# A change to a kernel

A Trainium2 kernel in Tile. Each change is traced through the code before it is run; then its result is given, and at the end why.

## The inputs

The reference program's inputs, by name, type and shape:

~~~text
x: float32 [8, 100, 512]
ctx_1024: float32 [8, 722, 512]
mask_BxS2_bk0: bool [8, 722]
L0_ffn_gate: float32 [512, 16]
L0_ffn_W1: float32 [16, 512, 1024]
L0_ffn_b1: float32 [16, 1024]
L0_ffn_W2: float32 [16, 1024, 512]
L0_ffn_b2: float32 [16, 512]
L1_xattn_ln_x_g: float32 [512]
L1_xattn_ln_x_b: float32 [512]
L1_xattn_ln_l_g: float32 [512]
L1_xattn_ln_l_b: float32 [512]
L1_xattn_q_gamma: float32 [64]
L1_xattn_k_gamma: float32 [64]
L1_xattn_W_q: float32 [512, 512]
L1_xattn_W_kv: float32 [512, 1024]
L1_xattn_W_out: float32 [512, 512]
L1_xattn_b_out: float32 [512]
L1_ffn_Wg: float32 [4, 512]
L1_ffn_bg: float32 [4]
L1_ffn_Wi: float32 [2048, 512]
L1_ffn_Wo: float32 [512, 2048]
L1_ffn_A: float32 [4, 4, 512]
L1_ffn_B: float32 [4, 2048, 4]
~~~

## The kernel

This version passes the check below. Parts that the changes do not touch are left out, as marked.

~~~python
from contextlib import ExitStack
import concourse.bass as bass
import concourse.tile as tile
from concourse import mybir
from concourse.bass import ds
from concourse.masks import make_identity
from concourse._compat import with_exitstack
F32 = mybir.dt.float32
U8 = mybir.dt.uint8
I32 = mybir.dt.int32
AF = mybir.ActivationFunctionType
ALU = mybir.AluOpType
AX = mybir.AxisListType
PSUM = bass.MemoryType.PSUM
P = 128
B, S, D = 8, 100, 512
S2 = 722
NTOK = B * S
NT = 7
NPAD = NT * P
DC = D // P
NE, HID = 16, 1024
HC = HID // P
TOPK = 3
CAPS = (256, 224) + (192,) * 5 + (160,) * 5 + (128,) * 4
BASES = tuple(sum(CAPS[:s]) for s in range(NE))
NROW, CMAX = sum(CAPS), CAPS[0]
NH, DH = 8, 64
NPAIR = NH // 2
KEYS = S2 + S
MW = (S2 + 3) // 4
KG = ((0, 4), (4, 7))
FE, FF, FTOPK = 4, 2048, 2
FC = FF // P
EPS = 1e-5
BIG = 1e30
FMAX = 3.4028234663852886e38
RC = 6
RLAST = S2 - (RC - 1) * P
KP, KC = 128, 7
KLAST = KEYS - (KC - 1) * KP
NCH, CW = 15, 49
LANES = NCH + 1
LAG = NCH - 1
NSTEP = S + LAG
GW = CW * (NCH + 1)
PIECES = (0, 17, 34, 51, 68, 85, 102, NSTEP)
JC = 4
def rows_of(c):
    return P if c < RC - 1 else RLAST
def key_rows(c):
    return KP if c < KC - 1 else KLAST
def tok_rows(t):
    return P if t < NT - 1 else NTOK - (NT - 1) * P
# ... lines 55 to 81 left out
):
    nc = tc.nc
    const = ctx.enter_context(tc.tile_pool(name="const", bufs=1))
    state = ctx.enter_context(tc.tile_pool(name="state", bufs=1))
    small = ctx.enter_context(tc.tile_pool(name="small", bufs=4))
    dist_d = tc.dram_tile([B, NSTEP + LANES - 1, GW], F32, name="dist_d")
    step_d = tc.dram_tile([NSTEP + LANES * B, B * GW], F32, name="step_d")
# ... lines 89 to 92 left out
    ident = const.tile([P, P], F32, name="ident")
    make_identity(nc, ident)
    ones = const.tile([P, P], F32, name="ones")
    nc.gpsimd.memset(ones, 1.0)
    lncol = const.tile([P, 4, DC], F32, name="lncol")
    nc.sync.dma_start(out=lncol, in_=ln_cols)
    gcol = const.tile([P, 2], F32, name="gcol")
    nc.sync.dma_start(out=gcol, in_=gamma_cols)
    qgs = const.tile([P, 1], F32, name="qgs")
    nc.vector.tensor_scalar_mul(qgs, gcol[:, 0:1], DH ** -0.5)
    X = state.tile([P, NT, D], F32, name="X")
# ... lines 104 to 107 left out
    def row_stats(rows, cnt, pool, tag):
        mv = pool.tile([P, cnt, 2], F32, tag=f"mv{tag}", name=f"mv{tag}")
        if any(r.shape[0] < P for r in rows):
            nc.gpsimd.memset(mv, 1.0)
        for i, r in enumerate(rows):
            n = r.shape[0]
            st = pool.tile([P, 6], F32, tag=f"st{tag}", name=f"st{tag}")
            nc.vector.bn_stats(st[:n], r)
            nc.vector.bn_aggr(mv[:n, i, :], st[:n])
        rstd = pool.tile([P, cnt], F32, tag=f"rs{tag}", name=f"rs{tag}")
# ... lines 118 to 120 left out
        shift = pool.tile([P, cnt], F32, tag=f"sh{tag}", name=f"sh{tag}")
        nc.vector.scalar_tensor_tensor(shift, mv[:, :, 0], -1.0, rstd, ALU.mult, ALU.mult)
        return rstd, shift
    def token_norm(work, psum, dst, scale=None, again=False):
        rstd, shift = row_stats([X[:, t, :] for t in range(NT)], NT, small, "t")
        if again:
            z = work.tile([P, NT, D], F32, tag="z", name="z", bufs=1)
            for t in range(NT):
                nc.scalar.activation(
                    z[:, t, :], X[:, t, :], AF.Identity, bias=shift[:, t : t + 1], scale=rstd[:, t : t + 1]
                )
            src = z
            rstd, shift = row_stats([z[:, t, :] for t in range(NT)], NT, small, "t")
        else:
            src = X
        for t in range(NT):
            xh = work.tile([P, D], F32, tag="xh", name="xh")
            nc.vector.tensor_scalar(
                xh, src[:, t, :], rstd[:, t : t + 1], shift[:, t : t + 1], ALU.mult, ALU.add
            )
            pt = psum.tile([P, D], F32, tag="mm", name="pt")
            for dc in range(DC):
                nc.tensor.transpose(pt[:, dc * P : (dc + 1) * P], xh[:, dc * P : (dc + 1) * P], ident)
            ptv = pt.rearrange("p (c n) -> p c n", c=DC)
            cols = ds(t * P, P)
            if again:
                for dc in range(DC):
                    nc.scalar.activation(
                        dst[:, dc, cols], ptv[:, dc, :], AF.Identity,
                        bias=lncol[:, 3, dc : dc + 1], scale=lncol[:, 2, dc : dc + 1],
                    )
            elif scale is None:
                nc.scalar.copy(dst[:, :, cols], ptv)
            else:
                nc.scalar.mul(dst[:, :, cols], ptv, scale)
    def softmax_rows(lg, ne, pool):
        mx = pool.tile([P, NT], F32, tag="smx", name="smx")
        nc.vector.tensor_reduce(mx, lg, AX.X, ALU.max)
        nc.vector.tensor_tensor(lg, lg, mx.unsqueeze(2).to_broadcast([P, NT, ne]), ALU.subtract)
        nc.scalar.activation(lg, lg, AF.Exp)
        sm = pool.tile([P, NT], F32, tag="ssm", name="ssm")
        nc.vector.tensor_reduce(sm, lg, AX.X, ALU.add)
        nc.vector.reciprocal(sm, sm)
        nc.vector.tensor_tensor(lg, lg, sm.unsqueeze(2).to_broadcast([P, NT, ne]), ALU.mult)
    def keep_topk(sc, ne, k, pool):
        tri = pool.tile([P, ne, ne], F32, tag="tri", name="tri")
# ... lines 167 to 173 left out
        ahead = pool.tile([P, NT, ne, ne], F32, tag="ahead", name="ahead")
        same = pool.tile([P, NT, ne, ne], F32, tag="same", name="same")
# ... lines 176 to 179 left out
        rank = pool.tile([P, NT, ne], F32, tag="rank", name="rank")
        nc.vector.tensor_reduce(rank, ahead, AX.X, ALU.add)
        nc.vector.scalar_tensor_tensor(sc, rank, float(k) - 0.5, sc, ALU.is_lt, ALU.mult)
    kv_scope = ctx.enter_context(ExitStack())
    kvw = kv_scope.enter_context(tc.tile_pool(name="kvw", bufs=1, side="right"))
    kps = kv_scope.enter_context(tc.tile_pool(name="kvpsum", bufs=4, space=PSUM, side="right"))
    wc = kvw.tile([P, DC, 2 * D], F32, name="wc")
    kbias = kvw.tile([P, D], F32, name="kbias")
    crstd = kvw.tile([P, B, RC], F32, name="crstd")
    far = const.tile([P, GW], F32, name="far")
    nc.gpsimd.memset(far, BIG)
    for r0, r1 in ((0, LAG), (LAG + S, NSTEP + LANES - 1)):
        nc.sync.dma_start(
            out=dist_d[:, r0:r1, :].rearrange("b r w -> r b w"), in_=far[: r1 - r0].unsqueeze(1).to_broadcast([r1 - r0, B, GW])
        )
    wave = ctx.enter_context(ExitStack())
    wv = wave.enter_context(tc.tile_pool(name="wave", bufs=1))
    dist = wv.tile([P, NSTEP, CW], F32, name="dist")
    C = wv.tile([P, NSTEP + 1, CW + 1], F32, name="C")
    with tc.tile_pool(name="dwork", bufs=2, side="right") as dw, tc.tile_pool(name="dpsum", bufs=4, space=PSUM) as dps:
        xm2 = dw.tile([P, DC, NPAD], F32, name="xm2", bufs=1)
        token_norm(dw, dps, xm2, scale=-2.0)
        pb = dps.tile([P, D], F32, tag="mm", name="pb")
        for dc in range(DC):
            xsq = dw.tile([P, NTOK], F32, tag="xsq", name="xsq")
# ... lines 205 to 210 left out
        bb = dw.tile([S, B], F32, name="bb", bufs=1)
        nc.vector.tensor_copy(bb, pb[:S, :B])
        dds = [dw.tile([S, GW], F32, name=f"dd{i}", bufs=1) for i in range(2)]
        for dd in dds:
            nc.gpsimd.memset(dd, BIG)
        def skewed(b):
            nc.scalar.dma_start(
                out=dist[b * LANES : (b + 1) * LANES],
                in_=bass.AP(
                    dist_d.tensor, dist_d.offset + b * (NSTEP + LANES - 1) * GW + NCH * CW,
                    [[GW - CW, LANES], [GW, NSTEP], [1, CW]],
                ),
            )
        for b in range(B):
            ct = dw.tile([P, DC, S2], F32, tag="ct", name="ct", bufs=4)
            nc.sync.dma_start(out=ct, in_=context_t[b].rearrange("(c p) i -> p c i", p=P))
            csq = dw.tile([P, DC, S2], F32, tag="csq", name="csq")
# ... lines 228 to 230 left out
            pd = [dps.tile([P, D], F32, tag="mm", name="pd") for _ in range(2)]
# ... lines 232 to 246 left out
            nc.scalar.dma_start(out=dist_d[b, LAG : LAG + S, :], in_=dd)
            if b > 0:
                skewed(b - 1)
        skewed(B - 1)
    zero = const.tile([P, D], F32, name="zero")
# ... lines 252 to 257 left out
    kvp = kv_scope.enter_context(tc.tile_pool(name="kv", bufs=2, side="right"))
    path = state.tile([B, S + 1], F32, name="path")
    vbias = state.tile([P, D], F32, name="vbias")
    vcol = state.tile([P, DC], F32, name="vcol")
    with tc.tile_pool(name="align", bufs=2) as al:
        two_i = al.tile([P, CW], F32, name="two_i", bufs=1)
        nc.gpsimd.iota(two_i, pattern=[[2, CW]], base=0, channel_multiplier=0, allow_small_or_imprecise_dtypes=True)
        two_i1 = al.tile([B, S2], F32, name="two_i1", bufs=1)
        nc.gpsimd.iota(two_i1, pattern=[[2, S2]], base=1, channel_multiplier=0, allow_small_or_imprecise_dtypes=True)
        lane = al.tile([P, B, LANES], F32, name="lane", bufs=1)
# ... lines 268 to 272 left out
        base = al.tile([P, 3], F32, name="base", bufs=1)
# ... lines 274 to 283 left out
        inner = al.tile([P, PIECES[1], CW], F32, name="inner", bufs=1)
        nc.gpsimd.memset(inner, 1.0)
        nc.gpsimd.memset(inner[:, :, 0:1], 0.0)
        def codes(s0, s1):
            sh = [P, s1 - s0, CW]
            up, diag, left = C[:, s0 + 1 : s1 + 1, 0:CW], C[:, s0:s1, 0:CW], C[:, s0:s1, 1 : CW + 1]
            u = al.tile(sh, F32, tag="u", name="u")
            v = al.tile(sh, F32, tag="v", name="v", bufs=1)
# ... lines 292 to 301 left out
        def over(k):
            return [i - i % LANES + min(i % LANES + k, LANES - 1) for i in range(32)]
        piece = 0
        for s in range(NSTEP):
            nc.vector.stream_shuffle(C[:, s + 1, 0:1], C[:, s, CW : CW + 1], over(1))
            best = al.tile([P, CW], F32, tag="best", name="best")
# ... lines 308 to 314 left out
        LEAD = LANES // 2
        last = al.tile([P, 2, LEAD + NSTEP], F32, name="last", bufs=1)
        moved = al.tile([P, LEAD + NSTEP], F32, name="moved", bufs=1)
# ... lines 318 to 328 left out
        for s0, s1 in zip(PIECES[-2::-1], PIECES[:0:-1]):
            F = C[:, s0 + 1 : s1 + 1, :]
# ... lines 331 to 335 left out
            nc.sync.dma_start(
                out=bass.AP(
                    step_d.tensor, step_d.offset + s0 * B * GW + B * GW - CW,
                    [[B * GW - CW, P], [B * GW, s1 - s0], [1, CW]],
                ),
                in_=dist[:, s0:s1, :],
            )
        nc.gpsimd.memset(path[:, S : S + 1], float(2 * (S2 - 1) + 1))
        third = al.tile([B, JC, S2], F32, name="third", bufs=1)
        rows = [t.rearrange("p s i -> p (s i)")[:B, : JC * S2].rearrange("p (j i) -> p j i", j=JC) for t in (C, dist)]
        rows.append(third)
        for n, j in enumerate(range(S - JC, -1, -JC)):
            scol = rows[(n + 2) % 3]
            nc.sync.dma_start(
                out=scol,
                in_=bass.AP(
                    step_d.tensor, step_d.offset + (LAG + j) * B * GW + (B - 1) * GW + CW,
                    [[LANES * B * GW - GW, B], [B * GW, JC], [1, S2]],
                ),
            )
            for i in range(JC - 1, -1, -1):
                junk = al.tile([B, S2], F32, tag="junk", name="junk", bufs=1)
                nc.vector.scalar_tensor_tensor(
                    junk, two_i1, path[:, j + i + 1 : j + i + 2], scol[:, i, :], ALU.is_le, ALU.mult,
                    accum_out=path[:, j + i : j + i + 1],
                )
    wave.close()
    with tc.tile_pool(name="sums", bufs=2) as sp, tc.tile_pool(name="spsum", bufs=4, space=PSUM) as sps:
        sel = sp.tile([B, B, P], F32, name="sel", bufs=1)
        nc.vector.tensor_copy(sel, ident[:B, :B].unsqueeze(2).to_broadcast([B, B, P]))
        pf = [sps.tile([P, D], F32, tag="mm", name="pf") for _ in range(2)]
# ... lines 367 to 372 left out
        fb = sp.tile([P, B, S + 1], F32, name="fb", bufs=1)
# ... lines 374 to 378 left out
        key = sp.tile([P, RC], F32, name="key", bufs=1)
# ... lines 380 to 382 left out
        on = sp.tile([P, RC, B, S], F32, name="on", bufs=1)
        for c in range(RC):
            below = sp.tile([P, B, S], F32, tag="below", name="below", bufs=1)
# ... lines 386 to 389 left out
        E = sp.tile([P, NT, D], F32, name="E", bufs=1)
        for b in range(B):
            cr = sp.tile([P, RC, D], F32, tag="cr2", name="cr2", bufs=3)
# ... lines 393 to 396 left out
            pe = sps.tile([P, D], F32, tag="mm", name="pe")
# ... lines 398 to 400 left out
            er = sp.tile([S, D], F32, tag="er", name="er")
# ... lines 402 to 411 left out
    xpool = ctx.enter_context(tc.tile_pool(name="xpool", bufs=1))
    xT = xpool.tile([P, DC, NPAD], F32, name="xT")
    def ranks(sc, ne, pool):
        other = sc.unsqueeze(2).to_broadcast([P, NT, ne, ne])
        own = sc.unsqueeze(3).to_broadcast([P, NT, ne, ne])
        ahead = pool.tile([P, NT, ne, ne], F32, tag="ahead", name="ahead")
        same = pool.tile([P, NT, ne, ne], F32, tag="same", name="same")
        nc.vector.tensor_tensor(ahead, other, own, ALU.is_gt)
        nc.vector.tensor_tensor(same, other, own, ALU.is_equal)
        nc.vector.tensor_tensor(same, same, tri.unsqueeze(1).to_broadcast([P, NT, ne, ne]), ALU.mult)
        nc.vector.tensor_tensor(ahead, ahead, same, ALU.add)
        rank = pool.tile([P, NT, ne], F32, tag="rank", name="rank")
        nc.vector.tensor_reduce(rank, ahead, AX.X, ALU.add)
        return rank
    halves = ((0, 4), (4, NT))
    with tc.tile_pool(name="moeg", bufs=1) as mg:
        xh = mg.tile([P, NT, D], F32, name="xh")
        b2r = mg.tile([NE, D], F32, name="b2r")
        nc.sync.dma_start(out=b2r, in_=b2)
        g = mg.tile([P, NT, NE], F32, name="g")
        gov = mg.tile([P, NT, NE], F32, name="gov")
        gk = mg.tile([P, NT, TOPK], F32, name="gk")
        seen = mg.tile([P, NT, TOPK], I32, name="seen")
        order = mg.tile([P, NE], I32, name="order")
        spill = mg.tile([P, 1], I32, name="spill")
        with tc.tile_pool(name="route", bufs=1) as mr, tc.tile_pool(name="rpsum", bufs=2, space=PSUM) as rps:
            wgate = mr.tile([P, DC, NE], F32, name="wgate")
            nc.sync.dma_start(out=wgate, in_=gate.rearrange("(c p) e -> p c e", p=P))
            tri = mr.tile([P, NE, NE], F32, name="tri")
# ... lines 441 to 445 left out
            before = mr.tile([P, P], F32, name="before")
# ... lines 447 to 451 left out
            real = mr.tile([P, NT], F32, name="real")
# ... lines 453 to 457 left out
            num = mr.tile([P, NE], F32, name="num")
            nc.gpsimd.iota(num, pattern=[[1, NE]], base=0, channel_multiplier=0, allow_small_or_imprecise_dtypes=True)
            spare = mr.tile([P, NT, TOPK], F32, name="spare")
# ... lines 461 to 464 left out
            caps = mr.tile([P, 2, NE], F32, name="caps")
# ... lines 466 to 469 left out
            pl = rps.tile([P, D], F32, tag="pl", name="pl", bufs=1)
            for t in range(NT):
# ... lines 472 to 474 left out
                pt = rps.tile([P, D], F32, tag="mm", name="pt")
# ... lines 476 to 487 left out
            chosen = mr.tile([P, NT, NE], F32, name="chosen")
# ... lines 489 to 491 left out
            upto = mr.tile([P, NT + 1, NE], F32, name="upto")
# ... lines 493 to 495 left out
            pw = rps.tile([P, D], F32, tag="mm", name="pw")
# ... lines 497 to 502 left out
            nth = mr.tile([P, NT + 1, NE], F32, name="nth")
# ... lines 504 to 507 left out
            ea = mr.tile([P, NE, NE], F32, name="ea")
            eb = mr.tile([P, NE, NE], F32, name="eb")
# ... lines 510 to 513 left out
            slot = mr.tile([P, NE], F32, name="slot")
# ... lines 515 to 519 left out
            eat = mr.tile([P, NE, NE], F32, name="eat")
# ... lines 521 to 525 left out
            orderf = mr.tile([P, NE], F32, name="orderf")
            nc.vector.tensor_reduce(orderf, eat, AX.X, ALU.add)
            nc.vector.tensor_copy(order, orderf)
            mine = mr.tile([P, 2, NE], F32, name="mine")
# ... lines 530 to 532 left out
            left = mr.tile([P, NE], F32, name="left")
            nc.vector.tensor_tensor(left, count, mine[:, 0, :], ALU.subtract)
            nc.vector.tensor_scalar_max(left, left, 0.0)
            spillf = mr.tile([P, 1], F32, name="spillf")
            nc.vector.tensor_reduce(spillf, left, AX.X, ALU.add)
            nc.vector.tensor_copy(spill, spillf)
            fits = mr.tile([P, NT, NE], F32, name="fits")
# ... lines 540 to 542 left out
            at = mr.tile([P, NT, NE], F32, name="at")
# ... lines 544 to 547 left out
            pick = mr.tile([P, NT, TOPK, NE], F32, name="pick")
# ... lines 549 to 551 left out
            placed = mr.tile([P, NT, TOPK], F32, name="placed")
            nc.vector.tensor_reduce(placed, pick, AX.X, ALU.add)
            part = mr.tile(wide, F32, name="part")
            nc.vector.tensor_tensor(part, pick, at.unsqueeze(2).to_broadcast(wide), ALU.mult)
            row = mr.tile([P, NT, TOPK], F32, name="row")
            nc.vector.tensor_reduce(row, part, AX.X, ALU.add)
            miss = mr.tile([P, NT, TOPK], F32, name="miss")
            nc.vector.tensor_scalar(miss, placed, -1.0, 1.0, ALU.mult, ALU.add)
            gone = mr.tile([P, NT, TOPK], F32, name="gone")
            nc.vector.tensor_tensor(gone, miss, spare, ALU.mult)
            nc.vector.tensor_tensor(gone, gone, row, ALU.add)
            sent = mr.tile([P, NT, TOPK], I32, name="sent")
# ... lines 564 to 578 left out
            gs = small.tile([P, NT], F32, tag="gs", name="gs")
# ... lines 580 to 587 left out
            gT = mr.tile([NE, NPAD], F32, name="gT")
            for t in range(NT):
                pg = rps.tile([P, D], F32, tag="mm", name="pg")
                nc.tensor.transpose(pg[:NE, :P], g[:, t, :], ident)
                nc.scalar.copy(gT[:, t * P : (t + 1) * P], pg[:NE, :P])
            for t in range(NT):
                n = tok_rows(t)
                po = rps.tile([P, D], F32, tag="mm", name="po")
# ... lines 596 to 598 left out
        mean = kvw.tile([P, P], F32, name="mean")
        nc.gpsimd.memset(mean, 1.0 / D)
        for half, dst in ((0, kbias), (1, vbias)):
            pb = kps.tile([P, D], F32, tag="mm", name="kvb")
# ... lines 603 to 608 left out
        pb = kps.tile([P, D], F32, tag="mm", name="kvc")
# ... lines 610 to 618 left out
        cm = kvw.tile([P, 2 * D], F32, name="cm")
        for half in range(2):
            pb = kps.tile([P, D], F32, tag="mm", name="kvm")
# ... lines 622 to 628 left out
        eps = kvw.tile([P, 1], F32, name="eps")
        nc.gpsimd.memset(eps, EPS)
        nc.gpsimd.memset(crstd, 1.0)
        minus = kvw.tile([P, 3 * NH], F32, name="minus")
        nc.gpsimd.memset(minus, -1.0)
        def invert(a, w):
            y, e = w[:, 0, :], w[:, 1, :]
            nc.gpsimd.tensor_tensor(y, a, minus[:, : a.shape[1]], ALU.pow)
            nc.gpsimd.tensor_tensor(e, a, y, ALU.mult)
            nc.gpsimd.tensor_scalar(e, e, -1.0, 2.0, ALU.mult, ALU.add)
            nc.gpsimd.tensor_tensor(a, y, e, ALU.mult)
        def deviations(b):
            tot = kvp.tile([P, 2, RC], F32, tag="tot", name="tot")
            cw = kvp.tile([P, RC, D], F32, tag="cr", name="cr", bufs=1)
            nc.gpsimd.dma_start(
                out=cw[:, : RC - 1, :], in_=context[b, : (RC - 1) * P, :].rearrange("(c p) d -> p c d", p=P)
            )
            nc.gpsimd.dma_start(out=cw[:RLAST, RC - 1, :], in_=context[b, (RC - 1) * P :, :])
            for c in range(RC):
                n = rows_of(c)
                cr = cw[:, c, :]
                junk = kvp.tile([P, D], F32, tag="crj", name="crj", bufs=1)
                nc.scalar.activation(junk[:n], cr[:n], AF.Identity, accum_out=tot[:n, 0, c : c + 1])
                nc.gpsimd.tensor_scalar(tot[:n, 0, c : c + 1], tot[:n, 0, c : c + 1], -1.0 / D, 0.0, ALU.mult, ALU.add)
                nc.scalar.activation(
                    junk[:n], cr[:n], AF.Square, bias=tot[:n, 0, c : c + 1], accum_out=tot[:n, 1, c : c + 1]
                )
                nc.scalar.activation(
                    crstd[:n, b, c : c + 1], tot[:n, 1, c : c + 1], AF.Sqrt, bias=eps[:n], scale=1.0 / D
                )
            invert(crstd[:, b, :], kvp.tile([P, 2, RC], F32, tag="inv", name="inv"))
        def products(b, ct, c0):
            k = kvp.tile([P, 3, D], F32, tag="k", name="k")
            vr = kvp.tile([P, 3, D], F32, tag="vr", name="vr")
            sq = kvp.tile([P, 3, NH, DH], F32, tag="sq", name="sq", bufs=1)
            for c in range(c0, c0 + 3):
                rs = crstd[:, b, c : c + 1]
                pk = kps.tile([P, D], F32, tag="mm", name="pk")
                pv = kps.tile([P, D], F32, tag="mm", name="pv")
                for ps, lo in ((pk, 0), (pv, D)):
                    for dc in range(DC):
                        nc.tensor.matmul(
                            ps, ct[:, dc, c * P : (c + 1) * P], wc[:, dc, lo : lo + D], start=dc == 0, stop=dc == DC - 1
                        )
                kc = k[:, c - c0, :]
                nc.scalar.mul(kc, pk, rs)
                nc.gpsimd.tensor_tensor(kc, kc, kbias, ALU.add)
                sc = sq[:, c - c0]
                nc.scalar.activation(sc, kc.rearrange("p (h d) -> p h d", h=NH), AF.Square)
                for w in (32, 16, 8):
                    nc.gpsimd.tensor_tensor(sc[:, :, :w], sc[:, :, :w], sc[:, :, w : 2 * w], ALU.add)
                nc.scalar.mul(vr[:, c - c0, :], pv, rs)
            full = 3 if c0 == 0 else 2
            nc.scalar.dma_start(
                out=v_d[b, c0 * P : (c0 + full) * P, :].rearrange("(c p) d -> p c d", p=P), in_=vr[:, :full, :]
            )
            if c0 > 0:
                for r0, r1 in ((0, RLAST // 16 * 16), (RLAST // 16 * 16, RLAST)):
                    nc.scalar.dma_start(out=v_d[b, (RC - 1) * P + r0 : (RC - 1) * P + r1, :], in_=vr[r0:r1, 2, :])
            rk = small.tile([P, 3, NH], F32, tag="rk", name="rk")
            for w in (4, 2):
                nc.gpsimd.tensor_tensor(sq[:, :, :, :w], sq[:, :, :, :w], sq[:, :, :, w : 2 * w], ALU.add)
            nc.gpsimd.tensor_tensor(rk, sq[:, :, :, 0], sq[:, :, :, 1], ALU.add)
            nc.scalar.activation(rk, rk, AF.Sqrt, scale=1.0 / DH)
            nc.gpsimd.tensor_scalar_max(rk, rk, 1e-8)
            invert(rk.rearrange("p c h -> p (c h)"), kvp.tile([P, 2, 3 * NH], F32, tag="invk", name="invk"))
            return b, c0, k, rk
        def keys(b, c0, k, rk):
            kt = kvp.tile([P, NPAIR, 3 * P], F32, tag="kt", name="kt", bufs=1)
            for c in range(3):
                kh = k[:, c, :].rearrange("p (h d) -> p h d", h=NH)
                nc.gpsimd.tensor_tensor(kh, kh, rk[:, c, :].unsqueeze(2).to_broadcast([P, NH, DH]), ALU.mult)
                ptk = kps.tile([P, D], F32, tag="mm", name="ptk")
                ptv = ptk.rearrange("p (c n) -> p c n", c=NPAIR)
                for hp in range(NPAIR):
                    nc.tensor.transpose(ptv[:, hp, :], k[:, c, hp * P : (hp + 1) * P], ident)
                nc.scalar.activation(kt[:, :, c * P : (c + 1) * P], ptv, AF.Copy, scale=gcol[:, 1:2])
            w = min(S2 - c0 * P, 3 * P)
            nc.scalar.dma_start(out=k_d[b, :, :, c0 * P : c0 * P + w], in_=kt[:, :, :w])
        behind = None
        for b in range(B):
            deviations(b)
            ct = kvp.tile([P, DC, RC * P], F32, tag="ctk", name="ctk")
# ... lines 712 to 720 left out
        with tc.tile_pool(name="moew", bufs=2) as mw, tc.tile_pool(name="moeh", bufs=2) as mh, tc.tile_pool(
            name="mpsum", bufs=2, space=PSUM
        ) as mps:
            for s in range(NE):
# ... lines 725 to 727 left out
                xr = mh.tile([P, 2, D], F32, tag="xr", name="xr", bufs=3)
                for i, (r, n) in enumerate(parts):
                    nc.sync.dma_start(out=xr[:n, i, :], in_=xs_d[base + r : base + r + n, :])
                b1t = mh.tile([P, HC], F32, tag="b1t", name="b1t")
                nc.sync.dma_start(out=b1t, in_=b1[ds(e, 1)].rearrange("o p c -> (o p) c"))
                w1t = mw.tile([P, DC, HID], F32, tag="w1", name="w1t")
                nc.sync.dma_start(out=w1t, in_=w1[ds(e, 1)].rearrange("o (c p) h -> p (o c) h", p=P))
                w2t = mw.tile([P, HC, D], F32, tag="w2", name="w2t")
                nc.sync.dma_start(out=w2t, in_=w2[ds(e, 1)].rearrange("o (c p) d -> p (o c) d", p=P))
                px = mps.tile([P, DC, CMAX], F32, tag="px", name="px", bufs=1)
# ... lines 738 to 740 left out
                xe = mh.tile([P, DC, CMAX], F32, tag="xe", name="xe")
                nc.vector.tensor_copy(xe[:, :, :cap], px[:, :, :cap])
                hT = mh.tile([P, HC, CMAX], F32, tag="hT", name="hT")
                for hc in range(HC):
                    ph = mps.tile([P, D], F32, tag="ph", name="ph")
# ... lines 746 to 751 left out
                yT = mh.tile([P, DC, CMAX], F32, tag="yT", name="yT")
                for dh in range(2):
                    py = mps.tile([P, 2, CMAX], F32, tag="py", name="py2")
# ... lines 755 to 761 left out
                yr = mh.tile([P, 2, D], F32, tag="yr", name="yr")
                for i, (r, n) in enumerate(parts):
                    pr = mps.tile([P, D], F32, tag="pr", name="pyr")
# ... lines 765 to 768 left out
            for t in range(NT):
                n = tok_rows(t)
                for k in range(TOPK):
                    back = mh.tile([P, D], F32, tag="back", name="back", bufs=4)
# ... lines 773 to 780 left out
        with tc.If(some > 0):
            with tc.tile_pool(name="spw", bufs=1) as mw, tc.tile_pool(name="sph", bufs=2) as mh, tc.tile_pool(
                name="sppsum", bufs=4, space=PSUM
            ) as mps:
                with tc.For_i(0, NE, 1) as e:
                    b1t = mh.tile([P, HC], F32, tag="b1t", name="sb1t")
                    nc.sync.dma_start(out=b1t, in_=b1[ds(e, 1)].rearrange("o p c -> (o p) c"))
                    w1t = mw.tile([P, DC, HID], F32, tag="w1", name="sw1t")
                    nc.sync.dma_start(out=w1t, in_=w1[ds(e, 1)].rearrange("o (c p) h -> p (o c) h", p=P))
                    w2t = mw.tile([P, HC, D], F32, tag="w2", name="sw2t")
                    nc.sync.dma_start(out=w2t, in_=w2[ds(e, 1)].rearrange("o (c p) d -> p (o c) d", p=P))
                    for t0, t1 in halves:
                        lo, hi = t0 * P, min(t1 * P, NTOK)
                        hT = mh.tile([P, HC, D], F32, tag="hT", name="shT", bufs=1)
                        for hc in range(HC):
                            ph = mps.tile([P, D], F32, tag="mm", name="sph_", bufs=4)
# ... lines 797 to 804 left out
                        for t in range(t0, t1):
                            n = tok_rows(t)
                            po = mps.tile([P, D], F32, tag="po", name="spo", bufs=4)
# ... lines 808 to 815 left out
    with tc.tile_pool(name="attnw", bufs=1) as aw:
        wo = aw.tile([P, DC, D], F32, name="wo")
        bo = aw.tile([P, D], F32, name="bo")
        wkv = aw.tile([P, DC, 2 * D], F32, name="wkv")
        qt = aw.tile([P, NPAIR, NTOK], F32, name="qt")
        oT = aw.tile([P, DC, NTOK], F32, name="oT")
        with tc.tile_pool(name="qkv", bufs=2) as qp, tc.tile_pool(name="qpsum", bufs=4, space=PSUM) as qps:
            wq = qp.tile([P, DC, D], F32, name="wq", bufs=1)
# ... lines 824 to 828 left out
            pbo = qps.tile([P, D], F32, tag="mm", name="pbo")
# ... lines 830 to 837 left out
            for b in range(B):
                cols = ds(b * S, S)
                pq = qps.tile([P, D], F32, tag="mm", name="pq")
                pk = qps.tile([P, D], F32, tag="mm", name="apk")
                pv = qps.tile([P, D], F32, tag="mm", name="apv")
# ... lines 843 to 845 left out
                vr = qp.tile([S, D], F32, tag="avr", name="avr")
                nc.vector.tensor_tensor(vr, pv[:S], vbias[:S], ALU.subtract)
                nc.sync.dma_start(out=v_d[b, S2:, :], in_=vr)
                rq = small.tile([S, 2, NH], F32, tag="rq", name="rq")
                for i, ps in enumerate((pq, pk)):
                    sq = qp.tile([S, D], F32, tag="asq", name="asq")
# ... lines 852 to 856 left out
                for i, ps in enumerate((pq, pk)):
                    qn = qp.tile([S, D], F32, tag="qn", name="qn")
# ... lines 859 to 862 left out
                    pt = qps.tile([P, D], F32, tag="tr", name="apt")
# ... lines 864 to 868 left out
                    else:
                        kl = qp.tile([P, NPAIR, S], F32, tag="kl", name="kl")
                        nc.scalar.activation(kl, ptv[:, :, :S], AF.Copy, scale=gcol[:, 1:2])
                        nc.sync.dma_start(out=k_d[b, :, :, S2:], in_=kl)
        with tc.tile_pool(name="attn", bufs=2) as at, tc.tile_pool(name="apsum", bufs=2, space=PSUM) as aps:
            sel = at.tile([P, NH, KP], F32, name="sel", bufs=1)
            nc.vector.tensor_copy(sel, ident[:, :NH].unsqueeze(2).to_broadcast([P, NH, KP]))
            nc.vector.tensor_copy(sel[DH:], ident[DH:, DH : DH + NH].unsqueeze(2).to_broadcast([DH, NH, KP]))
            mt = at.tile([KP, B, 2], I32, name="mt", bufs=1)
            nc.sync.dma_start(out=mt, in_=mask_t.rearrange("p (b w) -> p b w", b=B))
            mk = at.tile([KP, B, 8], F32, name="mk", bufs=1)
# ... lines 880 to 883 left out
            neg = at.tile([S, 2, P], F32, name="neg", bufs=1)
            nc.gpsimd.memset(neg, 0.0)
            def load(b):
                kt = at.tile([P, NPAIR, KEYS], F32, tag="akt", name="akt", bufs=3)
                nc.sync.dma_start(out=kt, in_=k_d[b])
                mw = at.tile([S, MW], I32, tag="mw", name="mw")
                nc.sync.dma_start(out=mw, in_=mask[b].partition_broadcast(S))
                mb = at.tile([S, KEYS], F32, tag="mb", name="mb")
                nc.gpsimd.memset(mb[:, S2:], 0.0)
                nc.vector.tensor_scalar(mb[:, :S2], mw.bitcast(U8)[:, :S2], -1.0, FMAX, ALU.add, ALU.mult)
                va = at.tile([KP, KC, D], F32, tag="va", name="va")
# ... lines 895 to 899 left out
                mx = small.tile([S, 2, NH], F32, tag="mx", name="mx")
                return dict(b=b, kt=kt, mb=mb, va=va, mx=mx)
            def maxima(st, hp, half):
                b, lo, hi = st["b"], *((0, D), (D, KEYS))[half]
                ps = [aps.tile([P, D], F32, tag="sc", name="psc") for _ in range(2)]
# ... lines 905 to 910 left out
                for i in range(2):
                    junk = at.tile([S, D], F32, tag="junk", name="junk")
# ... lines 913 to 917 left out
            def negated(st):
                row = neg[:, st["b"] % 2, :]
                for c0 in (0, DH):
                    nc.vector.tensor_tensor(row[:, c0 : c0 + NH], st["mx"][:, 0, :], st["mx"][:, 1, :], ALU.max)
                nc.vector.tensor_scalar_mul(row, row, -1.0)
                pn = aps.tile([P, D], F32, tag="tr", name="pn", bufs=1)
                nc.tensor.transpose(pn[:, :S], row, ident[:S, :S])
                st["neg"] = at.tile([P, S], F32, tag="negt", name="negt")
                nc.vector.tensor_copy(st["neg"], pn[:, :S])
            def weights(st, hp, c0, c1):
                b, nk = st["b"], c1 - c0
                ps = aps.tile([P, 2, D], F32, tag="st", name="pst")
# ... lines 930 to 943 left out
                et = at.tile([KP, 4, 2, S], F32, tag="et", name="et", bufs=4)
# ... lines 945 to 951 left out
            def sums(st, hp, c0, c1, et):
                if hp == 0 and c0 == 0:
                    st["po"] = aps.tile([P, NPAIR, S], F32, tag="po", name="apo", bufs=1)
                    st["ws"] = at.tile([P, NPAIR, 2, S], F32, tag="ws", name="ws")
# ... lines 956 to 964 left out
                if c0 == 0:
                    st["two"] = at.tile([P, 2, 2, S], F32, tag="two", name="two")
                    nc.gpsimd.tensor_tensor(st["two"], et[:, 0:2], et[:, 2:4], ALU.add)
# ... lines 968 to 972 left out
            def finish(st):
                pw = aps.tile([P, D], F32, tag="tr", name="pws", bufs=1)
                for i in range(2):
                    nc.tensor.matmul(
                        pw[i * DH : (i + 1) * DH, : NPAIR * S].rearrange("p (c n) -> p c n", c=NPAIR), ones[:, :DH],
                        st["ws"][:, :, i, :], start=True, stop=True,
                    )
                rs = at.tile([P, NPAIR, S], F32, tag="rs", name="rs", bufs=1)
                nc.vector.reciprocal(rs, pw[:, : NPAIR * S].rearrange("p (c n) -> p c n", c=NPAIR))
                nc.vector.tensor_tensor(oT[:, :, st["b"] * S : (st["b"] + 1) * S], st["po"], rs, ALU.mult)
            def project(t):
                n = tok_rows(t)
                py = aps.tile([P, D], F32, tag="tr", name="py", bufs=1)
                for dc in range(DC):
                    nc.tensor.matmul(
                        py[:n], oT[:, dc, t * P : t * P + n], wo[:, dc, :], start=dc == 0, stop=dc == DC - 1
                    )
                nc.vector.tensor_tensor(X[:n, t, :], X[:n, t, :], py[:n], ALU.add)
# ... lines 991 to 1017 left out
    with tc.tile_pool(name="ffn", bufs=1) as fp, tc.tile_pool(name="ffnt", bufs=3) as ft, tc.tile_pool(
        name="fpsum", bufs=2, space=PSUM
    ) as fps:
        wi = fp.tile([P, DC, FF], F32, name="wi")
        wot = fp.tile([P, FC, D], F32, name="wot")
# ... lines 1023 to 1028 left out
        wgt = fp.tile([P, DC, FE], F32, name="wgt")
        nc.gpsimd.dma_start(out=wgt, in_=wg_t.rearrange("(c p) e -> p c e", p=P))
        bgr = fp.tile([P, FE], F32, name="bgr")
        nc.gpsimd.dma_start(out=bgr, in_=bg.partition_broadcast(P))
        at_ = fp.tile([P, DC, P], F32, name="at_")
        nc.gpsimd.dma_start(out=at_, in_=a_t.rearrange("(c p) r -> p c r", p=P))
        bt = fp.tile([P, FF], F32, name="bt")
        nc.gpsimd.dma_start(out=bt, in_=b_t)
        token_norm(ft, fps, xT)
        pl = fps.tile([P, D], F32, tag="mm", name="fpl")
# ... lines 1039 to 1044 left out
        w = fp.tile([P, NT, FE], F32, name="w")
# ... lines 1046 to 1051 left out
        wT = fp.tile([FE, NPAD], F32, name="wT")
        for t in range(NT):
            pg = fps.tile([P, D], F32, tag="mm", name="fpg")
            nc.tensor.transpose(pg[:FE, :P], w[:, t, :], ident)
            nc.scalar.copy(wT[:, t * P : (t + 1) * P], pg[:FE, :P])
        fsel = fp.tile([FE, FE, P], F32, name="fsel")
        nc.vector.tensor_copy(fsel, ident[:FE, :FE].unsqueeze(2).to_broadcast([FE, FE, P]))
        N2 = NTOK // 2
        wb = fp.tile([P, FE, NTOK], F32, name="wb")
        low = fp.tile([P, NTOK], F32, name="low")
        for hh in range(2):
            cols = ds(hh * N2, N2)
            for e in range(FE):
                pw = fps.tile([P, D], F32, tag="mm", name="pw")
                nc.tensor.matmul(pw[:, :N2], fsel[:, e, :], wT[:, cols], start=True, stop=True)
                nc.scalar.copy(wb[:, e, cols], pw[:, :N2])
            pr = fps.tile([P, D], F32, tag="mm", name="pr")
# ... lines 1069 to 1073 left out
        hw = fp.tile([P, FC, NTOK], F32, name="hw")
        for fc in range(FC):
            for hh in range(2):
                cols = ds(hh * N2, N2)
                pb = fps.tile([P, D], F32, tag="mm", name="fpb")
# ... lines 1079 to 1083 left out
                base = ft.tile([P, N2], F32, tag="base", name="base")
                nc.scalar.copy(base, pb[:, :N2])
                for e in range(FE):
                    plo = fps.tile([P, D], F32, tag="lo", name="plo", bufs=4)
# ... lines 1088 to 1091 left out
                    z = ft.tile([P, N2], F32, tag="z", name="z")
# ... lines 1093 to 1098 left out
        for t in range(NT):
            n = tok_rows(t)
            po = fps.tile([P, D], F32, tag="mm", name="fpo")
# ... lines 1102 to 1105 left out
            res = ft.tile([P, D], F32, tag="res", name="res")
# ... lines 1107 to 1150 left out
def kernel(**inputs):
# ... lines 1152 to 1155 left out
    for name, a in _layout(inputs).items():
        arrays[f"in_{name}"] = a
        args.append(nc.dram_tensor(f"in_{name}", a.shape, mybir.dt.from_np(a.dtype), kind="ExternalInput").ap())
    args.append(nc.dram_tensor("out_0", (NTOK, D), F32, kind="ExternalOutput").ap())
# ... lines 1160 to 1164 left out
~~~

## The check

Each version is built for the chip and then run in the instruction-level simulator with its race detector on. The run must end, and the outputs must be finite and agree with the reference within bounds. A version can fail by a data race, a semaphore race, a deadlock, NaN or inf, wrong values, a read of memory that it has not written, or a refusal by the build. The simulator fills memory that was never written with NaN and refuses most reads of bytes that still belong to an earlier tile. Tile gives a tile its slot at its first write; tiles of one tag take their slots in the order in which the code first writes them, while other ready work may be reordered; a deadlock over slots is found when the kernel is built.

## Change 1, to the kernel above

~~~diff
--- before.py
+++ after.py
@@ -84,8 +84,8 @@
     const = ctx.enter_context(tc.tile_pool(name="const", bufs=1))
     state = ctx.enter_context(tc.tile_pool(name="state", bufs=1))
     small = ctx.enter_context(tc.tile_pool(name="small", bufs=4))
-    dist_d = tc.dram_tile([B, NSTEP + LANES - 1, GW], F32, name="dist_d")
-    step_d = tc.dram_tile([NSTEP + LANES * B, B * GW], F32, name="step_d")
+    dist_d = tc.dram_tile([NSTEP + LANES * B, B * GW], F32, name="dist_d")
+    step_d = tc.dram_tile([P, NSTEP, CW], F32, name="step_d")
     k_d = tc.dram_tile([B, P, NPAIR, KEYS], F32, name="k_d")
     v_d = tc.dram_tile([B, KEYS, D], F32, name="v_d")
     xs_d = tc.dram_tile([NROW + NPAD * TOPK, D], F32, name="xs_d")
@@ -182,21 +182,27 @@
         nc.vector.scalar_tensor_tensor(sc, rank, float(k) - 0.5, sc, ALU.is_lt, ALU.mult)
     kv_scope = ctx.enter_context(ExitStack())
     kvw = kv_scope.enter_context(tc.tile_pool(name="kvw", bufs=1, side="right"))
-    kps = kv_scope.enter_context(tc.tile_pool(name="kvpsum", bufs=4, space=PSUM, side="right"))
     wc = kvw.tile([P, DC, 2 * D], F32, name="wc")
     kbias = kvw.tile([P, D], F32, name="kbias")
     crstd = kvw.tile([P, B, RC], F32, name="crstd")
     far = const.tile([P, GW], F32, name="far")
     nc.gpsimd.memset(far, BIG)
+    RW = B * GW
+    spread = []
     for r0, r1 in ((0, LAG), (LAG + S, NSTEP + LANES - 1)):
-        nc.sync.dma_start(
-            out=dist_d[:, r0:r1, :].rearrange("b r w -> r b w"), in_=far[: r1 - r0].unsqueeze(1).to_broadcast([r1 - r0, B, GW])
+        spread.append(
+            nc.sync.dma_start(
+                out=bass.AP(
+                    dist_d.tensor, dist_d.offset + r0 * RW + RW - GW, [[RW, r1 - r0], [LANES * RW - GW, B], [1, GW]]
+                ),
+                in_=far[: r1 - r0].unsqueeze(1).to_broadcast([r1 - r0, B, GW]),
+            )
         )
     wave = ctx.enter_context(ExitStack())
     wv = wave.enter_context(tc.tile_pool(name="wave", bufs=1))
     dist = wv.tile([P, NSTEP, CW], F32, name="dist")
     C = wv.tile([P, NSTEP + 1, CW + 1], F32, name="C")
-    with tc.tile_pool(name="dwork", bufs=2, side="right") as dw, tc.tile_pool(name="dpsum", bufs=4, space=PSUM) as dps:
+    with tc.tile_pool(name="dwork", bufs=2, side="right") as dw, tc.tile_pool(name="dpsum", bufs=6, space=PSUM) as dps:
         xm2 = dw.tile([P, DC, NPAD], F32, name="xm2", bufs=1)
         token_norm(dw, dps, xm2, scale=-2.0)
         pb = dps.tile([P, D], F32, tag="mm", name="pb")
@@ -213,14 +219,8 @@
         dds = [dw.tile([S, GW], F32, name=f"dd{i}", bufs=1) for i in range(2)]
         for dd in dds:
             nc.gpsimd.memset(dd, BIG)
-        def skewed(b):
-            nc.scalar.dma_start(
-                out=dist[b * LANES : (b + 1) * LANES],
-                in_=bass.AP(
-                    dist_d.tensor, dist_d.offset + b * (NSTEP + LANES - 1) * GW + NCH * CW,
-                    [[GW - CW, LANES], [GW, NSTEP], [1, CW]],
-                ),
-            )
+        pst = dps.tile([P, B * 2 * RC], F32, name="pst", bufs=1)
+        mom = dw.tile([P, B, 2, RC], F32, name="mom", bufs=1)
         for b in range(B):
             ct = dw.tile([P, DC, S2], F32, tag="ct", name="ct", bufs=4)
             nc.sync.dma_start(out=ct, in_=context_t[b].rearrange("(c p) i -> p c i", p=P))
@@ -228,6 +228,15 @@
             nc.scalar.activation(csq, ct, AF.Square)
             nc.vector.tensor_tensor(csq[:, 0:2, :], csq[:, 0:2, :], csq[:, 2:4, :], ALU.add)
             nc.vector.tensor_tensor(csq[:, 0, :], csq[:, 0, :], csq[:, 1, :], ALU.add)
+            nc.vector.tensor_tensor(csq[:, 2:4, :], ct[:, 0:2, :], ct[:, 2:4, :], ALU.add)
+            nc.vector.tensor_tensor(csq[:, 2, :], csq[:, 2, :], csq[:, 3, :], ALU.add)
+            for k, src in ((0, 2), (1, 0)):
+                for c in (*range(1, RC), 0):
+                    n, at = rows_of(c), (b * 2 + k) * RC + c
+                    nc.tensor.matmul(
+                        pst[:n, at : at + 1], csq[:, src, c * P : c * P + n], ones[:, 0:1],
+                        start=b == k == 0 and c == 1, stop=b == B - 1 and k == 1 and c == 0,
+                    )
             pd = [dps.tile([P, D], F32, tag="mm", name="pd") for _ in range(2)]
             cols = ((0, D), (D, S2))
             for i, (lo, hi) in enumerate(cols):
@@ -244,10 +253,21 @@
                     dd[:, CW + lo : CW + hi], pd[i][:S, : hi - lo], bb[:, b : b + 1], 0.0, ALU.add, ALU.max
                 )
             nc.scalar.activation(dd[:, CW : CW + S2], dd[:, CW : CW + S2], AF.Sqrt)
-            nc.scalar.dma_start(out=dist_d[b, LAG : LAG + S, :], in_=dd)
-            if b > 0:
-                skewed(b - 1)
-        skewed(B - 1)
+            r0, c0 = LAG + b * LANES, (B - 1 - b) * GW
+            spread.append(nc.scalar.dma_start(out=dist_d[r0 : r0 + S, c0 : c0 + GW], in_=dd))
+        for i, one in enumerate(spread):
+            for two in spread[:i]:
+                tc.declare_no_dep(one.ins, two.ins, reason="batches and margins do not overlap")
+        pstv = pst.rearrange("p (b k c) -> p b k c", b=B, k=2)
+        nc.gpsimd.memset(crstd, 1.0)
+        for c0, c1 in ((0, RC - 1), (RC - 1, RC)):
+            m, r = mom[: rows_of(c0), :, :, c0:c1], crstd[: rows_of(c0), :, c0:c1]
+            nc.vector.tensor_scalar(m, pstv[: rows_of(c0), :, :, c0:c1], 1.0 / D, None, ALU.mult)
+            nc.vector.tensor_tensor(r, m[:, :, 0, :], m[:, :, 0, :], ALU.mult)
+            nc.vector.tensor_tensor(r, m[:, :, 1, :], r, ALU.subtract)
+            nc.vector.tensor_scalar(r, r, 0.0, EPS, ALU.max, ALU.add)
+        nc.scalar.activation(crstd, crstd, AF.Sqrt)
+        nc.vector.reciprocal(crstd, crstd)
     zero = const.tile([P, D], F32, name="zero")
     nc.gpsimd.memset(zero, 0.0)
     nc.gpsimd.dma_start(
@@ -256,14 +276,18 @@
     )
     nc.gpsimd.dma_start(out=ys_d[NROW : NROW + 1, :], in_=zero[0:1])
     kvp = kv_scope.enter_context(tc.tile_pool(name="kv", bufs=2, side="right"))
+    kps = kv_scope.enter_context(tc.tile_pool(name="kvpsum", bufs=4, space=PSUM, side="right"))
     path = state.tile([B, S + 1], F32, name="path")
     vbias = state.tile([P, D], F32, name="vbias")
     vcol = state.tile([P, DC], F32, name="vcol")
     with tc.tile_pool(name="align", bufs=2) as al:
         two_i = al.tile([P, CW], F32, name="two_i", bufs=1)
         nc.gpsimd.iota(two_i, pattern=[[2, CW]], base=0, channel_multiplier=0, allow_small_or_imprecise_dtypes=True)
-        two_i1 = al.tile([B, S2], F32, name="two_i1", bufs=1)
-        nc.gpsimd.iota(two_i1, pattern=[[2, S2]], base=1, channel_multiplier=0, allow_small_or_imprecise_dtypes=True)
+        two_i1 = al.tile([B, NCH * CW], F32, name="two_i1", bufs=1)
+        nc.gpsimd.iota(
+            two_i1, pattern=[[-2 * CW, NCH], [2, CW]], base=2 * CW * LAG + 1, channel_multiplier=0,
+            allow_small_or_imprecise_dtypes=True,
+        )
         lane = al.tile([P, B, LANES], F32, name="lane", bufs=1)
         nc.gpsimd.iota(
             lane, pattern=[[0, B], [-2 * CW, LANES]], base=2 * CW * LAG, channel_multiplier=0,
@@ -303,6 +327,12 @@
             return [i - i % LANES + min(i % LANES + k, LANES - 1) for i in range(32)]
         piece = 0
         for s in range(NSTEP):
+            if s == PIECES[piece]:
+                s1 = PIECES[piece + 1]
+                nc.sync.dma_start(
+                    out=dist[:, s:s1, :],
+                    in_=bass.AP(dist_d.tensor, dist_d.offset + s * RW + RW - CW, [[RW - CW, P], [RW, s1 - s], [1, CW]]),
+                )
             nc.vector.stream_shuffle(C[:, s + 1, 0:1], C[:, s, CW : CW + 1], over(1))
             best = al.tile([P, CW], F32, tag="best", name="best")
             nc.vector.tensor_tensor(best, C[:, s, 1 : CW + 1], C[:, s, 0:CW], ALU.min)
@@ -333,32 +363,25 @@
                 F[:, :, 1:], dist[:, s0:s1, :], carry[:, s0:s1].unsqueeze(2).to_broadcast([P, s1 - s0, CW]), ALU.max
             )
             nc.vector.tensor_tensor(dist[:, s0:s1, :], F[:, :, 1:], F[:, :, :CW], ALU.subtract)
+            nc.sync.dma_start(out=step_d[:, s0:s1, :], in_=dist[:, s0:s1, :])
+        nc.gpsimd.memset(path[:, S : S + 1], float(2 * (S2 - 1) + 1))
+        W = NCH * CW
+        more = al.tile([B, 4, W], F32, name="more", bufs=1)
+        rows = [C.rearrange("p s i -> p (s i)")[:B, i * W : (i + 1) * W] for i in range(7)]
+        rows += [more[:, i, :] for i in range(4)]
+        for j in range(S - 1, -1, -1):
+            scol = rows[j % len(rows)]
             nc.sync.dma_start(
-                out=bass.AP(
-                    step_d.tensor, step_d.offset + s0 * B * GW + B * GW - CW,
-                    [[B * GW - CW, P], [B * GW, s1 - s0], [1, CW]],
+                out=scol.rearrange("b (c i) -> b c i", c=NCH),
+                in_=bass.AP(
+                    step_d.tensor, step_d.offset + (j + LAG) * CW,
+                    [[LANES * NSTEP * CW, B], [(NSTEP - 1) * CW, NCH], [1, CW]],
                 ),
-                in_=dist[:, s0:s1, :],
-            )
-        nc.gpsimd.memset(path[:, S : S + 1], float(2 * (S2 - 1) + 1))
-        third = al.tile([B, JC, S2], F32, name="third", bufs=1)
-        rows = [t.rearrange("p s i -> p (s i)")[:B, : JC * S2].rearrange("p (j i) -> p j i", j=JC) for t in (C, dist)]
-        rows.append(third)
-        for n, j in enumerate(range(S - JC, -1, -JC)):
-            scol = rows[(n + 2) % 3]
-            nc.sync.dma_start(
-                out=scol,
-                in_=bass.AP(
-                    step_d.tensor, step_d.offset + (LAG + j) * B * GW + (B - 1) * GW + CW,
-                    [[LANES * B * GW - GW, B], [B * GW, JC], [1, S2]],
-                ),
-            )
-            for i in range(JC - 1, -1, -1):
-                junk = al.tile([B, S2], F32, tag="junk", name="junk", bufs=1)
-                nc.vector.scalar_tensor_tensor(
-                    junk, two_i1, path[:, j + i + 1 : j + i + 2], scol[:, i, :], ALU.is_le, ALU.mult,
-                    accum_out=path[:, j + i : j + i + 1],
-                )
+            )
+            junk = al.tile([B, W], F32, tag="junk", name="junk", bufs=1)
+            nc.vector.scalar_tensor_tensor(
+                junk, two_i1, path[:, j + 1 : j + 2], scol, ALU.is_le, ALU.mult, accum_out=path[:, j : j + 1]
+            )
     wave.close()
     with tc.tile_pool(name="sums", bufs=2) as sp, tc.tile_pool(name="spsum", bufs=4, space=PSUM) as sps:
         sel = sp.tile([B, B, P], F32, name="sel", bufs=1)
@@ -626,41 +649,10 @@
             nc.scalar.copy(cm[:, half * D : (half + 1) * D], pb)
         for dc in range(DC):
             nc.gpsimd.tensor_tensor(wc[:, dc, :], wc[:, dc, :], cm, ALU.subtract)
-        eps = kvw.tile([P, 1], F32, name="eps")
-        nc.gpsimd.memset(eps, EPS)
-        nc.gpsimd.memset(crstd, 1.0)
-        minus = kvw.tile([P, 3 * NH], F32, name="minus")
-        nc.gpsimd.memset(minus, -1.0)
-        def invert(a, w):
-            y, e = w[:, 0, :], w[:, 1, :]
-            nc.gpsimd.tensor_tensor(y, a, minus[:, : a.shape[1]], ALU.pow)
-            nc.gpsimd.tensor_tensor(e, a, y, ALU.mult)
-            nc.gpsimd.tensor_scalar(e, e, -1.0, 2.0, ALU.mult, ALU.add)
-            nc.gpsimd.tensor_tensor(a, y, e, ALU.mult)
-        def deviations(b):
-            tot = kvp.tile([P, 2, RC], F32, tag="tot", name="tot")
-            cw = kvp.tile([P, RC, D], F32, tag="cr", name="cr", bufs=1)
-            nc.gpsimd.dma_start(
-                out=cw[:, : RC - 1, :], in_=context[b, : (RC - 1) * P, :].rearrange("(c p) d -> p c d", p=P)
-            )
-            nc.gpsimd.dma_start(out=cw[:RLAST, RC - 1, :], in_=context[b, (RC - 1) * P :, :])
-            for c in range(RC):
-                n = rows_of(c)
-                cr = cw[:, c, :]
-                junk = kvp.tile([P, D], F32, tag="crj", name="crj", bufs=1)
-                nc.scalar.activation(junk[:n], cr[:n], AF.Identity, accum_out=tot[:n, 0, c : c + 1])
-                nc.gpsimd.tensor_scalar(tot[:n, 0, c : c + 1], tot[:n, 0, c : c + 1], -1.0 / D, 0.0, ALU.mult, ALU.add)
-                nc.scalar.activation(
-                    junk[:n], cr[:n], AF.Square, bias=tot[:n, 0, c : c + 1], accum_out=tot[:n, 1, c : c + 1]
-                )
-                nc.scalar.activation(
-                    crstd[:n, b, c : c + 1], tot[:n, 1, c : c + 1], AF.Sqrt, bias=eps[:n], scale=1.0 / D
-                )
-            invert(crstd[:, b, :], kvp.tile([P, 2, RC], F32, tag="inv", name="inv"))
         def products(b, ct, c0):
             k = kvp.tile([P, 3, D], F32, tag="k", name="k")
             vr = kvp.tile([P, 3, D], F32, tag="vr", name="vr")
-            sq = kvp.tile([P, 3, NH, DH], F32, tag="sq", name="sq", bufs=1)
+            rk = kvp.tile([P, 3, NH], F32, tag="rk", name="rk")
             for c in range(c0, c0 + 3):
                 rs = crstd[:, b, c : c + 1]
                 pk = kps.tile([P, D], F32, tag="mm", name="pk")
@@ -673,10 +665,6 @@
                 kc = k[:, c - c0, :]
                 nc.scalar.mul(kc, pk, rs)
                 nc.gpsimd.tensor_tensor(kc, kc, kbias, ALU.add)
-                sc = sq[:, c - c0]
-                nc.scalar.activation(sc, kc.rearrange("p (h d) -> p h d", h=NH), AF.Square)
-                for w in (32, 16, 8):
-                    nc.gpsimd.tensor_tensor(sc[:, :, :w], sc[:, :, :w], sc[:, :, w : 2 * w], ALU.add)
                 nc.scalar.mul(vr[:, c - c0, :], pv, rs)
             full = 3 if c0 == 0 else 2
             nc.scalar.dma_start(
@@ -685,16 +673,18 @@
             if c0 > 0:
                 for r0, r1 in ((0, RLAST // 16 * 16), (RLAST // 16 * 16, RLAST)):
                     nc.scalar.dma_start(out=v_d[b, (RC - 1) * P + r0 : (RC - 1) * P + r1, :], in_=vr[r0:r1, 2, :])
-            rk = small.tile([P, 3, NH], F32, tag="rk", name="rk")
-            for w in (4, 2):
-                nc.gpsimd.tensor_tensor(sq[:, :, :, :w], sq[:, :, :, :w], sq[:, :, :, w : 2 * w], ALU.add)
-            nc.gpsimd.tensor_tensor(rk, sq[:, :, :, 0], sq[:, :, :, 1], ALU.add)
+            junk = kvp.tile([P, DH], F32, tag="kjunk", name="kjunk", bufs=1)
+            for c in range(3):
+                for h in range(NH):
+                    nc.scalar.activation(
+                        junk, k[:, c, h * DH : (h + 1) * DH], AF.Square, accum_out=rk[:, c, h : h + 1]
+                    )
             nc.scalar.activation(rk, rk, AF.Sqrt, scale=1.0 / DH)
-            nc.gpsimd.tensor_scalar_max(rk, rk, 1e-8)
-            invert(rk.rearrange("p c h -> p (c h)"), kvp.tile([P, 2, 3 * NH], F32, tag="invk", name="invk"))
             return b, c0, k, rk
         def keys(b, c0, k, rk):
             kt = kvp.tile([P, NPAIR, 3 * P], F32, tag="kt", name="kt", bufs=1)
+            nc.vector.tensor_scalar_max(rk, rk, 1e-8)
+            nc.vector.reciprocal(rk, rk)
             for c in range(3):
                 kh = k[:, c, :].rearrange("p (h d) -> p h d", h=NH)
                 nc.gpsimd.tensor_tensor(kh, kh, rk[:, c, :].unsqueeze(2).to_broadcast([P, NH, DH]), ALU.mult)
@@ -707,7 +697,6 @@
             nc.scalar.dma_start(out=k_d[b, :, :, c0 * P : c0 * P + w], in_=kt[:, :, :w])
         behind = None
         for b in range(B):
-            deviations(b)
             ct = kvp.tile([P, DC, RC * P], F32, tag="ctk", name="ctk")
             nc.gpsimd.memset(ct[:, :, S2:], 0.0)
             nc.gpsimd.dma_start(out=ct[:, :, :S2], in_=context_t[b].rearrange("(c p) i -> p c i", p=P))
~~~

### Trace

1. Diff in order.
- `dist_d` becomes `[242, 6272]` and `step_d` becomes `[128, 114, 49]`, both in DRAM.
- `kps` opens after `kvp` instead of before `dwork`; `dps` grows from 4 to 6 slots.
- The margin writes use a hand-built access pattern, and all writes of `dist_d` are collected in `spread`.
- `skewed` goes. New tiles `pst` (PSUM) and `mom`; 12 one-column matmuls per batch go into `pst`.
- `declare_no_dep` is called between all pairs of `spread`. `crstd` is now computed in `dwork`.
- `two_i1` is 735 wide and blocked by lane. `dist` is loaded per piece inside the step loop.
- `step_d` is written straight, and read one `j` at a time into 11 row buffers (7 in `C`, 4 in `more`).
- `eps`, `minus`, `invert`, `deviations` go. `rk` moves to `kvp`, is made with `accum_out`, and is inverted on VectorE in `keys`.

2. Does the `dist_d` geometry match the old one? NSTEP=114, LANES=16, GW=784, RW=6272. The read starts at `s * RW + RW - CW` with partition step `RW - CW`, so partition p reads row s+p, column 6272-49(p+1). For p=16b+l that is row s+16b+l and column (7-b)*784+(15-l)*49. The batch write goes to row `LAG + b * LANES`, column `(B - 1 - b) * GW`. Relative to the batch, lane l reads row s+l and column 735-49l. The removed `skewed` read offset `NCH * CW`=735 with steps GW-CW and GW, which is the same cell. The case p=127 gives column 0, and s=113, p=127 gives row 240, inside 242.

3. Is every cell that is read written? Relative rows needed are 0 to 113+15=128. The margins write 0..13 and 114..128, and `dd` writes 14..113. The margin pattern steps `LANES * RW - GW` per batch, so batch b lands at row r0+16b and column (7-b)*784, the same block. All 784 columns of `dd` are filled, since both `dds` are memset to BIG. No unwritten byte is left there.

4. Does `declare_no_dep` drop an order that is needed? The pairs are two margins and eight batches. Batches occupy different column blocks, and within one block the margins and the batch occupy different rows. No two of the ten writes share a byte, so the dropped edges protect nothing. Reuse of `dd` two batches later is a dependency on the SBUF tile between a DMA and a compute write, which is not one of the declared pairs. The piece loads of `dist` together overlap every writer and are not in `spread`; their read-after-write edges stay with Tile's tracking. The only residue is how the builder records several writers, which no printed line contradicts.

5. Are the piece loads placed in time? At s=0, piece 0: load 0:17. A middle trip, s=51 with piece 3, loads 51:68. The last, s=102 with piece 6, loads 102:114. This needs `piece` to have advanced when s reaches each boundary; the lines that advance it are left out, as is the body of `codes`. Later lines read `dist[:, s0:s1, :]` as codes beside F from `C`, which fits per-piece processing after the steps of that piece. All 128 partitions are loaded, so lane 15 has its BIG column too.

6. PSUM space. In `dwork`: 6 `mm` banks plus `pst` (96 fp32 = 384 bytes, one bank) make 7 of 8. `kps` is not open then. Later `kps` 4 + `sps` 4 = 8, and `kps` 4 + `rps` 3 = 7. Fits.

7. Written bits of `pst`. Only b=0, k=0, c=1 has `start`. It has n=128, so it clears the whole bank on all four quadrants, as the Trainium skill's PSUM page states. Every other matmul writes its own column `(b * 2 + k) * RC + c` once, finds the bit clear and overwrites. For c=5, n=82: the bits are set for three whole quadrants of that column, including partitions 82..95, but nothing writes that column again. Could k=1 go before the start matmul, since `csq[:, 0]` is ready earlier than `csq[:, 2]`? Two TensorE accesses to one bank of a tile keep queue order under Tile, so `start` stays first. The last trip, b=7, k=1, c=0, carries `stop` with n=128.

8. Moments. `csq[:, 0]` is the sum of squares over the four chunks; `csq[:, 2:4]` is overwritten only after the first add has read it, on the same engine under Tile's dependency. Then `csq[:, 2]` is the plain sum. Source 2 feeds k=0 and source 0 feeds k=1. The contraction against `ones[:, 0:1]` gives sums over 512 channels with n rows out. The read back covers columns c=0..4 on 128 partitions and c=5 on `[:82]`, so unwritten PSUM rows are never read. VectorE takes one PSUM input, writes `mom` in SBUF, and `r` becomes max(E[x²]-m², 0)+EPS. Rows 82..127 of the last column keep the memset 1.0, so Sqrt and reciprocal are finite. The cancellation is mild unless the mean dwarfs the deviation, and the sums are fp32.

9. `step_d` reading. Partition 16b+c, step j+LAG-c: the pattern is `LANES * NSTEP * CW` per batch and `(NSTEP - 1) * CW` per lane, one partition on and one step back. Lane c at step s held row s+c-14, so row j is right. First trip j=99: c=0 reads step 113, c=14 step 99. Last trip j=0: c=14 reads step 0. All lie in range, and all 114 steps are written by the reversed pieces. `two_i1` for lane c starts at 98*14+1-98c = 2*49*(14-c)+1, matching the columns.

10. The 13 extra columns 722..734: `two_i1` there is at least 1445, while `path` starts at 2*721+1=1443. The mask is 0, and a finite difference adds nothing. These cells are computed by existing arithmetic from BIG distances; `codes` is partly left out, but the old store sent the same cells.

11. Row buffers. 7*735=5145 fits `C`'s 115*50=5750 floats per partition. `rows[99 % 11]` is `C` at 0:735; its load must follow the last reads of `C`, and slices of the same tile are tracked. Reuse after 11 rows is ordered the same way. `more` takes 11,760 bytes against 11,552 for `third`; with `two_i1` and `junk` the growth is a few hundred bytes, while `kvp` loses `cr`, `crj` and `sq`. Space closes.

12. `rk` in `kvp` with 2 slots instead of 4: it has the same lifetime as `k`, already 2 slots, from `products` to the matching `keys`. Each of the 24 `accum_out` columns is written before the Sqrt reads `rk`; the removed `deviations` used the accumulator on a fresh tile the same way, and the Trainium skill describes it as the sum along the free dimension. Rows past 82 hold `kbias` over zeroed `ct`, so they are finite. VectorE then clamps at 1e-8 and inverts before GpSimd multiplies, equal to what `invert` gave. Could removed names still be used? `row_stats` runs before `eps` existed, so it cannot depend on it; the printed remainder has no other use.

13. Weighing. No fault was found in layout, written bits, spaces or lifetimes. The riskiest new access is the piece load of `dist` from `dist_d` after the writers' mutual edges are dropped; disjoint blocks `c0 : c0 + GW` and each load's own overlap with the writers of the cells that it reads close it. Small doubt stays about the unseen `piece` lines and the builder's record of writers. The forecast is a pass.

Verdict before the run: it passes the check (chance of passing: 79 in 100).

### Result

The version passed the check.

## Why change 1 passed

A near version read memory that it had not written, or went out of bounds:

~~~text
RuntimeError: Attempt to read data for psum tensor pst_247 (id: 9) accessed memory that's partially uninitialized
~~~

From that version to this one:

~~~diff
--- before.py
+++ after.py
@@ -232,9 +232,9 @@
             nc.vector.tensor_tensor(csq[:, 2, :], csq[:, 2, :], csq[:, 3, :], ALU.add)
             for k, src in ((0, 2), (1, 0)):
-                for c in range(RC):
+                for c in (*range(1, RC), 0):
                     n, at = rows_of(c), (b * 2 + k) * RC + c
                     nc.tensor.matmul(
                         pst[:n, at : at + 1], csq[:, src, c * P : c * P + n], ones[:, 0:1],
-                        start=b == k == c == 0, stop=b == B - 1 and k == 1 and c == RC - 1,
+                        start=b == k == 0 and c == 1, stop=b == B - 1 and k == 1 and c == 0,
                     )
             pd = [dps.tile([P, D], F32, tag="mm", name="pd") for _ in range(2)]
@@ -259,8 +259,12 @@
             for two in spread[:i]:
                 tc.declare_no_dep(one.ins, two.ins, reason="batches and margins do not overlap")
-        nc.vector.tensor_scalar(mom, pst.rearrange("p (b k c) -> p b k c", b=B, k=2), 1.0 / D, None, ALU.mult)
-        nc.vector.tensor_tensor(crstd, mom[:, :, 0, :], mom[:, :, 0, :], ALU.mult)
-        nc.vector.tensor_tensor(crstd, mom[:, :, 1, :], crstd, ALU.subtract)
-        nc.vector.tensor_scalar(crstd, crstd, 0.0, EPS, ALU.max, ALU.add)
+        pstv = pst.rearrange("p (b k c) -> p b k c", b=B, k=2)
+        nc.gpsimd.memset(crstd, 1.0)
+        for c0, c1 in ((0, RC - 1), (RC - 1, RC)):
+            m, r = mom[: rows_of(c0), :, :, c0:c1], crstd[: rows_of(c0), :, c0:c1]
+            nc.vector.tensor_scalar(m, pstv[: rows_of(c0), :, :, c0:c1], 1.0 / D, None, ALU.mult)
+            nc.vector.tensor_tensor(r, m[:, :, 0, :], m[:, :, 0, :], ALU.mult)
+            nc.vector.tensor_tensor(r, m[:, :, 1, :], r, ALU.subtract)
+            nc.vector.tensor_scalar(r, r, 0.0, EPS, ALU.max, ALU.add)
         nc.scalar.activation(crstd, crstd, AF.Sqrt)
         nc.vector.reciprocal(crstd, crstd)
~~~

The riskiest place is the read of `pst`. `rows_of(5)` is RLAST = 722 - 640 = 82, so `pst[:n, at : at + 1]` leaves partitions 82 to 127 unwritten in the c = 5 column of each batch and moment: 16 of the 96 columns.

The near version read the whole tile with `pst.rearrange("p (b k c) -> p b k c", b=B, k=2)` on all 128 partitions. Its message names `pst_247` as "partially uninitialized". It gives no rows, but those are the ones that no printed line writes.

The passing version reads twice: c = 0 to 4 on 128 partitions, and c = 5 through `pstv[: rows_of(c0), :, :, c0:c1]` on 82. `nc.gpsimd.memset(crstd, 1.0)` fills the rows that this skips, so the Sqrt and reciprocal over the whole of `crstd` meet only written, finite values.

The rule is the checker's: PSUM never written may as a rule not be read; the message shows it applied. The near diff also moves the `stop` matmul from an 82-row chunk to c = 0 with 128 rows. Whether that alone mattered is not run. The single `start`, now at c = 1, also has 128 rows, so by the skill page on PSUM it clears the bank on all four quadrants; each later matmul writes its own column once and overwrites.

On a chip. No chip run of this version is shown, and a pass in the simulator leaves that open.

The trace in hindsight. The forecast was right. Step 8 decided it: "columns c=0..4 on 128 partitions and c=5 on `[:82]`", with the memset 1.0 behind it, is what separates this version's read from the near one's; the order of the matmuls differs too. Step 7 adds the `start` on 128 rows. 

The last step ranked the `dist` piece load as riskiest rather than this read. Step 5 rested on the left-out advance of `piece` and body of `codes`, step 10 on finite values from `codes`, and the slot lifetime in step 12 partly on the left-out loop that calls `keys`. The pass settles those, and the builder's record of several writers, for this simulator run only.

To carry over. When partial-height matmuls fill columns of one PSUM tile, compare the rows written in each column with the rows the evacuating read covers, and check that the rows skipped have another writer before a whole-tile operation reads the result.
